# A change to a kernel

A Trainium2 kernel in raw Bass. Each change is traced through the code before it is run; then its result is given, and at the end why.

## The inputs

From the reference program:

~~~python
kernel_name = 'mk_gnn_preln_d1_gnn_r16_8da1f6'
~~~

The reference program's inputs, by name, type and shape:

~~~text
x: float32 [6250, 64]
src: int32 [206250]
dst: int32 [206250]
edge_attr_64: float32 [206250, 64]
L0_gnn_enc_node_w: float32 [64, 64]
L0_gnn_enc_node_b: float32 [64]
L0_gnn_enc_edge_w: float32 [64, 64]
L0_gnn_enc_edge_b: float32 [64]
L0_gnn_ln_g: float32 [4, 64]
L0_gnn_ln_b: float32 [4, 64]
L0_gnn_mlp1_w: float32 [4, 64, 128]
L0_gnn_mlp1_b: float32 [4, 128]
L0_gnn_mlp_ln_g: float32 [4, 128]
L0_gnn_mlp_ln_b: float32 [4, 128]
L0_gnn_mlp2_w: float32 [4, 128, 64]
L0_gnn_mlp2_b: float32 [4, 64]
L0_gnn_t: float32 [4]
~~~

## The kernel

This version passes the check below. Parts that the changes do not touch are left out, as marked.

~~~python
import concourse.bass as bass
from concourse import mybir
from contextlib import ExitStack
N_NODES = 6250
N_EDGES = 206250
C = 64
BANK = 512
C2 = 2 * C
LAYERS = 4
P = 128
STREAMS = 4
LANES = 32
N = 256
W = 2 * N
BLOCKS = N // LANES
CHUNKS = 202
PAIRS = CHUNKS // 2
N2 = 2 * N
W2 = 2 * W
QUADS = CHUNKS // 4
SLOT_PAIRS = (QUADS + 1, QUADS)
assert CHUNKS % 4 == 2
QUARTER = CHUNKS * N
SHARE = -(-N_EDGES // STREAMS)
LAST_EDGE = SHARE - (CHUNKS - 1) * N - 1
LAST_BLOCKS = LAST_EDGE // LANES + 1
LAST = LAST_BLOCKS * LANES
assert 0 <= LAST_EDGE < N
EDGE_ROWS = STREAMS * QUARTER
COLS = EDGE_ROWS // P
assert COLS * P == EDGE_ROWS and EDGE_ROWS >= N_EDGES
RUN = N2 + 1
# ... lines 33 to 38 stand in the diff
GROUPS = TILES // GROUP
assert GROUPS * GROUP == TILES
WIDTHS = (4, 7, 7, 7, 7, 7, 6, 4)
NODE_GROUPS = len(WIDTHS)
FIRST = tuple(sum(WIDTHS[:i]) for i in range(NODE_GROUPS))
assert sum(WIDTHS) == TILES and max(WIDTHS) <= GROUP
FIND = 512
FIND_BLOCKS = EDGE_ROWS // FIND
SEEK = TILES + 2
# ... lines 48 to 55 left out
MARK_TILES = 2 * LANES
HEADS = 2 * LANES
# ... lines 58 to 62 left out
def build_program(nc, x, src, dst, dst_blocks, few, ids, attr, enc_w, edge_w, w1, w2, rows, columns, final_row, consts, out):
# ... lines 64 to 67 left out
    ds = bass.ds
# ... lines 69 to 71 left out
    marks_v = marks.rearrange("k (b j a i) -> a j k b i", b=2, j=LANES, a=P // LANES)
# ... lines 73 to 77 left out
    resets_v = resets.rearrange("(g q) n -> g (q n)", g=STREAMS).rearrange("g (m n) -> m g n", n=N2)
    tracks_v = tracks.rearrange("(a m p w) o -> m a p (w o)", a=TRACK_PARTS, m=PAIRS, w=TRACK)
    ctx = ExitStack()
    with ctx:
        def sb(name, shape, dt=f32):
            return ctx.enter_context(nc.sbuf_tensor(name, shape, dt))
        def sem(name):
            return ctx.enter_context(nc.semaphore(name))
# ... lines 86 to 129 left out
        gathered = [sb(f"gathered{u}", [P, W2]) for u in range(2)]
        edges = [sb(f"edges{u}", [P, EDGE_COLS]) for u in range(2)]
# ... lines 132 to 134 left out
        idx_all = sb("idx_all", [P, CHUNKS * BLOCKS], i32)
        idx_s = [sb(f"idx_s{u}", [P, 2 * BLOCKS], i32) for u in range(2)]
        reset_s = [edges[u][:, W2:EDGE_COLS].bitcast(bf16) for u in range(2)]
        track = [sb(f"track{u}", [P, TRACK]) for u in range(2)]
        message = [track[u][:, 0:2 * RUN] for u in range(2)]
        maxima = [track[u][:, 2 * RUN:4 * RUN] for u in range(2)]
        decay = [sb(f"decay{s}", [P, W]) for s in range(2)]
        run = [sb(f"run{s}", [P, 2 * W]) for s in range(2)]
        rows_out = [sb(f"rows_out{u}", [P, 2 * 2 * W]) for u in range(2)]
# ... lines 144 to 182 left out
        psum = ctx.enter_context(nc.psum_tensor("psum", [P, 8 * BANK], f32))
        logit = [psum[:, BANK * s:BANK * s + W] for s in range(2)]
        weight = [psum[:, BANK * (2 + s):BANK * (2 + s) + W] for s in range(2)]
        wmsg = psum[:, 4 * BANK:4 * BANK + W]
        made_ps = psum[:, 5 * BANK:5 * BANK + W]
        turned = [psum[:, BANK * (6 + s):BANK * (6 + s) + W] for s in range(2)]
# ... lines 189 to 200 left out
        lack_ps = conv_ps[0:ONES, C2:2 * C2]
        enc_ps = [conv_ps, psum[:, 4 * BANK:4 * BANK + GROUP * C]]
        const_in = sem("const_in")
        params_in = sem("params_in")
        x_in = sem("x_in")
        dst_in = sem("dst_in")
        seek_in = sem("seek_in")
        empty_out = sem("empty_out")
        attr_in = [sem(f"attr_in{s}") for s in range(2)]
        idx_in = sem("idx_in")
        idx_ready = sem("idx_ready")
        edges_in = [sem(f"edges_in{u}") for u in range(2)]
        rows_in = [sem(f"rows_in{i}") for i in range(4)]
        set_up = sem("set_up")
        made = sem("made")
        columns_ready = sem("columns_ready")
        prepare_steps = sem("prepare_steps")
        mix_ready = sem("mix_ready")
        mixed = sem("mixed")
        weights_ready = sem("weights_ready")
        resets_made = sem("resets_made")
        resets_out = sem("resets_out")
        reset_in = [sem(f"reset_in{s}") for s in range(2)]
        product_done = sem("product_done")
        product_copied = sem("product_copied")
        product_out = [sem(f"product_out{u}") for u in range(2)]
        turn_done = sem("turn_done")
        summed = sem("summed")
        message_done = sem("message_done")
        logit_done = sem("logit_done")
        scanned = sem("scanned")
# ... lines 232 to 234 left out
        weighted = sem("weighted")
        accumulated = sem("accumulated")
        rows_ready = sem("rows_ready")
# ... lines 238 to 295 left out
        out_ready = sem("out_ready")
        out_stored = sem("out_stored")
        block = ctx.enter_context(nc.Block())
        def wait(eng, s, count):
            if not (isinstance(count, int) and count <= 0):
                eng.wait_ge(s, count)
        def hold(eng, passed, s, count):
            if not (isinstance(count, int) and count <= 0):
                eng.wait_ge(s, count)
# ... lines 305 to 324 stand in the diff
            return pairs[:, :].rearrange("p (t m) -> p t m", m=2)[:, :, 0]
        def halves(columns):
            return columns.rearrange("p (q w) -> p q w", q=2)
        def pairs_before(layer, j, u):
            return SLOT_PAIRS[u] * layer + j
        def table_stores(layer):
            return 16 * (GROUPS + NODE_GROUPS * layer)
        def all_layers(eng, body):
            body(0)
            with eng.Fori(1, LAYERS) as layer:
                body(layer)
# ... lines 336 to 343 left out
        def tiles(i, width):
            return slice(FIRST[i] * width, (FIRST[i] + WIDTHS[i]) * width)
        @block.sync
        def _(sp):
# ... lines 348 to 354 left out
            def load_resets(m, u):
                sp.dma_start(made_resets[u],
                             resets_v[m].unsqueeze(1).to_broadcast([STREAMS, LANES, N2])).then_inc(reset_in[u], 16)
# ... lines 358 to 361 left out
            def load_edges(m, u):
                sp.dma_start(edges[u][:, :], edge_rows[m]).then_inc(edges_in[u], 16)
# ... lines 364 to 371 left out
            sp.dma_start(columns_s[:, :], columns).then_inc(columns_in, 16)
# ... lines 373 to 386 left out
                store_products(u, 0, u)
            for u in range(2):
                sp.wait_ge(product_out[u], 16)
                load_edges(u, u)
                load_resets(2 + u, u)
            with sp.Fori(0, GROUPS) as g:
                sp.wait_ge(enc["z"], g + 1)
                sp.dma_start(table_v[:, ds(g * GROUP, GROUP), :],
                             tab[:, ds(g * GROUP * C, GROUP * C)].rearrange("p (t c) -> p t c", c=C)).then_inc(table_out, 16)
# ... lines 396 to 403 stand in the diff
                    after = u if known and m + 2 >= PAIRS else m + 2
                    if isinstance(layer, int):
                        if not known or m + 2 < PAIRS:
                            sp.wait_ge(product_out[u], 16 * (j + 2))
                        if not known or m + LEAD + 1 < PAIRS:
                            load_resets(m + LEAD + 1, u)
                        if not known or m + LEAD < PAIRS:
                            store_products(m + LEAD, j + 1 + u, 1 - u)
                        if not known or m + LEAD + 2 < PAIRS:
                            load_attr(m + LEAD + 2, 1 - u)
# ... lines 414 to 425 stand in the diff
                        for a in range(P // LANES):
                            for k in range(TARGETS):
                                sp.dma_start(marks_v[a, :, k], mark_turned[LANES * a:LANES * a + LANES, MARK_TILES * k:MARK_TILES * k + MARK_TILES]
                                             .rearrange("p (b i) -> p b i", i=LANES)).then_inc(marks_out, 16)
                pair_quads(sp, layer, pair, tail=LEAD + 2 if isinstance(layer, int) else 3)
                if isinstance(layer, int):
                    sp.wait_ge(marks_out, 16 * TARGETS * P // LANES)
                for i in range(NODE_GROUPS + 2):
                    if i < NODE_GROUPS:
                        wait(sp, hid_done, layer * NODE_GROUPS + i)
                        sp.dma_start(preT[MARKS:ONES, 0:WIDTHS[i] * P], marks[:, tiles(i, P)]).then_inc(marks_in, 16)
                    if i >= 2:
                        at = i - 2
                        sp.wait_ge(tab_ready, layer * NODE_GROUPS + at + 1)
                        sp.dma_start(table_v[:, FIRST[at]:FIRST[at] + WIDTHS[at], :],
                                     tab[:, tiles(at, C)].rearrange("p (t c) -> p t c", c=C)).then_inc(table_out, 16)
# ... lines 442 to 445 left out
            for u in range(2):
                sp.wait_ge(edges_in[u], 16 * (pairs_before(LAYERS, 0, u) + 1))
# ... lines 448 to 459 left out
            sp.wait_ge(resets_out, 16)
        @block.gpsimd
        def _(pool):
            for t in range(SEEK):
                hold(pool, pool_passed, block_found, t // GROUP + 1)
                if t >= GROUP:
                    hold(pool, pool_passed, *counts_until(t - GROUP))
                pool.indirect_dma_start(
                    found_rows[t % GROUP], None, dst_blocks,
# ... lines 469 to 481 stand in the diff
                            gathered[u][:, at:at + C], None, table,
                            bass.IndirectOffsetOnAxis(ap=idx_s[u][:, col:col + 1], axis=0)).then_inc(rows_in[i], 16)
                chunk_quads(pool, layer, chunk)
                for u in range(2):
                    hold(pool, pool_passed, track_stored[u], 16 * SLOT_PAIRS[u] * (layer + 1))
                if isinstance(layer, int):
                    pool.wait_ge(head_ready, 1)
                for i in range(4):
                    pool.indirect_dma_start(
                        head_parts[:, i:i + 1], None, tracks,
                        bass.IndirectOffsetOnAxis(ap=head_i[0:HEADS, i:i + 1], axis=0)).then_inc(heads_in, 16)
                for u in range(2):
                    hold(pool, pool_passed, rows_stored[u], 16 * SLOT_PAIRS[u] * (layer + 1))
                for i in range(2):
                    pool.indirect_dma_start(
                        head_rows[:, C2 * i:C2 * i + C2], None, state[0:EDGE_ROWS, :],
                        bass.IndirectOffsetOnAxis(ap=head_row_i[0:TARGETS, i:i + 1], axis=0)).then_inc(heads_in, 16)
                hold(pool, pool_passed, empty_out, 16)
                if isinstance(layer, int):
                    pool.wait_ge(end_ready, 1)
                for i in range(NODE_GROUPS):
                    if i >= 2:
                        hold(pool, pool_passed, pre_ready, layer * NODE_GROUPS + i - 1)
                    for tile in range(FIRST[i], FIRST[i] + WIDTHS[i]):
                        pool.indirect_dma_start(
                            ends[:, tile, :], None, state,
                            bass.IndirectOffsetOnAxis(ap=end_i[:, tile:tile + 1], axis=0)).then_inc(ends_part[i], 16)
            all_layers(pool, layer_body)
        @block.tensor
        def _(pe):
            def products(n, j, u, st):
                if st == 0:
                    pe.wait_ge(attr_in[u], 16 * (j + 1))
                wait(pe, product_copied, n)
                for q in range(2):
                    for half in range(2):
                        at, col = N2 * half + N * st, P * (2 * q + half)
                        last = pe.matmul(made_ps[:, N * q:N * q + N], edgew_s[:, col:col + P], attr_s[u][:, at:at + N],
# ... lines 520 to 559 left out
            def layer_body(layer):
                if isinstance(layer, int):
                    products(6, 1, 1, 0)
                    products(7, 1, 1, 1)
                    with pe.Fori(2, QUADS) as j:
                        for i in range(4):
                            products(4 * j + i, j, i // 2, i % 2)
                    for n in range(4 * QUADS, CHUNKS):
                        products(n, QUADS, 0, n % 2)
# ... lines 569 to 629 left out
        def _(act):
            def copy_products(u, st):
                act.activation(made_s[u][:, W * st:W * st + W], made_ps, ACT.Copy).then_inc(product_copied, 1)
# ... lines 633 to 638 left out
            def encode_norm(g):
                wait(act, enc["T"], g - 1)
                for i in range(GROUP):
                    t = g * GROUP + i
                    last = act.activation(pre[g % 2][:, C * i:C * i + C], x_s[:, C * t:C * t + C], ACT.Relu,
                                          bias=shift[:, t:t + 1], scale=rstd[:, t:t + 1])
                last.then_inc(enc["pre"], 1)
            def encode_copy(g):
                act.wait_ge(enc["T"], g + 1)
                wait(act, enc["mm"], g - 1)
                act.activation(encT[g % 2][0:C, :], encT_ps[g % 2], ACT.Copy).then_inc(enc["Tcopy"], 1)
            def encode_table(g):
                act.wait_ge(enc["mm"], g + 1)
                act.activation(tab[:, g * GROUP * C:(g + 1) * GROUP * C], enc_ps[g % 2], ACT.Copy).then_inc(enc["z"], 1)
# ... lines 653 to 677 left out
            for u in range(2):
                act.activation(idx_s[u][:, :], idx_all[:, 2 * BLOCKS * u:2 * BLOCKS * u + 2 * BLOCKS], ACT.Copy).then_inc(idx_ready, 1)
            for t in group_of(6):
                count_in_block(t)
            for n in range(4, 6):
                act.wait_ge(product_done, n + 1)
                act.wait_ge(product_out[0], 16)
                copy_products(0, n % 2)
# ... lines 686 to 735 stand in the diff
                    if isinstance(layer, int) and (not isinstance(k, int) or k + 2 * LEAD < CHUNKS):
                        if s == 0:
# ... lines 738 to 746 stand in the diff
                def copy_pre(i):
                    n = layer * NODE_GROUPS + i
                    act.wait_ge(preT_done, n + 1)
                    wait(act, hid_done, n)
                    act.activation(preT[0:C, 0:WIDTHS[i] * P], preT_ps[0:C, 0:WIDTHS[i] * P], ACT.Copy).then_inc(preT_copied, 1)
                def spread_hidden(i):
                    n = layer * NODE_GROUPS + i
                    act.wait_ge(hid_done, n + 1)
# ... lines 755 to 761 left out
                def scale_hidden(i):
# ... lines 763 to 765 left out
                    for j in range(WIDTHS[i]):
                        last = act.activation(norm[:, C2 * j:C2 * j + C2], hid_ps[:, C2 * j:C2 * j + C2], ACT.Copy,
                                              scale=rstd1[:, j:j + 1])
                    last.then_inc(norm_ready, 1)
                def relu_norm(i):
# ... lines 771 to 773 left out
                    act.activation(normT[:, 0:WIDTHS[i] * P], normT_ps[:, 0:WIDTHS[i] * P], ACT.Relu,
# ... lines 775 to 799 left out
        def _(v):
# ... lines 801 to 817 left out
            v.tensor_tensor(piece_bias[:, 4:6], piece_bias[:, 4:6], head_tmp[:, 0, :], ALU.mult).then_inc(seek_steps, 1)
            v.wait_ge(seek_steps, 5)
            v.tensor_scalar(piece_bias[:, :], piece_bias[:, :], BIG, -BIG, ALU.mult, ALU.add).then_inc(seek_steps, 1)
# ... lines 821 to 831 left out
            def count_in_blocks(group):
                for t in group:
# ... lines 834 to 836 left out
                    v.tensor_scalar(run[0][:, FIND * (done % 2):FIND * (done % 2) + FIND], found_rows[t % GROUP], seek[:, t:t + 1], 0.0, ALU.is_le, ALU.add,
                                    accum_out=found[:, 1, t:t + 1]).then_inc(counted, 1)
            def mark_resets():
# ... lines 840 to 845 left out
                v.tensor_scalar(resets_s[:, :], apart, -BIG, None, ALU.mult).then_inc(resets_made, 1)
                v.wait_ge(resets_made, 1)
            def prepare_mix(layer):
                v.tensor_scalar(t_col[:, :], columns_s[:, ds(layer * 6 + 4, 1)], 1.0, None, ALU.mult)
# ... lines 850 to 853 left out
            def prepare(layer):
                steps = 2 * layer
                v.memset(maxima[0][:, 0:1], -BIG)
                v.memset(maxima[0][:, RUN:RUN + 1], -BIG).then_inc(carry_ready, 1)
                hold(v, dve_passed, carry_ready, layer + 1)
                hold(v, dve_passed, params_in, 48 * (layer + 1))
                v.tensor_scalar(neg_beta[:, :], beta_row, -1.0, None, ALU.mult)
                v.tensor_scalar(mean_junk[:, 0:C], w2_s[:, 0:C], -1.0 / C, 0.0, ALU.mult, ALU.add, accum_out=neg_means[:, 0:1])
                v.tensor_scalar(mean_junk[:, C:C2], b2_row, -1.0 / C, 0.0, ALU.mult, ALU.add,
# ... lines 863 to 867 left out
                v.tensor_scalar(mean_junk[0:DEPTH, :], small_ps[0:DEPTH, 0:C2], -1.0 / C2, 0.0, ALU.mult, ALU.add,
# ... lines 869 to 886 left out
            v.scalar_tensor_tensor(shift[:, :], means(moments), -1.0, rstd[:, :], ALU.mult, ALU.mult).then_inc(enc["shift"], 1)
# ... lines 888 to 895 left out
            v.memset(run[1][:, :], 0.0).then_inc(set_up, 1)
# ... lines 897 to 906 left out
            for g in range(0, GROUPS, 2):
                signs = found[:, 1, GROUP * g:GROUP * g + GROUP]
                last = v.tensor_scalar(signs, signs, 0.5, FIND / 2.0, ALU.mult, ALU.add)
# ... lines 910 to 913 left out
            def find_ends():
                v.wait_ge(halves_ready, 2)
                upto_all = find_tmp[:, 0, :]
                upto, first, last_in, first_in, odd, even_at, odd_at, row, part, has = (find_tmp[:, i, 0:TILES] for i in range(10))
                v.scalar_tensor_tensor(upto_all, found[:, 0, :], float(FIND), found[:, 1, :], ALU.mult, ALU.add).then_inc(end_steps, 1)
                v.wait_ge(end_steps, 1)
                at, _, off, low, lane = (head_tmp[:, i, :] for i in range(5))
                v.tensor_scalar(at, upto_all[:, TILES:SEEK], q1, q3, ALU.max, ALU.min).then_inc(end_steps, 1)
                v.wait_ge(end_steps, 2)
                v.tensor_tensor(at, at, head_sign, ALU.mult).then_inc(end_steps, 1)
                v.wait_ge(end_steps, 3)
                v.tensor_tensor(at, at, head_off, ALU.add).then_inc(end_steps, 1)
                v.wait_ge(end_steps, 4)
                at_i, pair_i, low_i, lane_i, block_at = (head_place[:, i, :] for i in range(5))
                v.tensor_copy(at_i, at).then_inc(end_steps, 1)
                v.wait_ge(end_steps, 5)
                v.tensor_scalar(pair_i, at_i, 9, None, ALU.logical_shift_right)
                v.tensor_scalar(low_i, at_i, N2 - 1, None, ALU.bitwise_and)
                v.tensor_scalar(lane_i, at_i, LANES - 1, None, ALU.bitwise_and)
                v.tensor_scalar(block_at, at_i, 5, 2 * BLOCKS - 1, ALU.logical_shift_right, ALU.bitwise_and).then_inc(end_steps, 1)
                v.wait_ge(end_steps, 6)
                v.tensor_copy(at, pair_i)
                v.tensor_copy(low, low_i)
# ... lines 937 to 939 left out
                v.scalar_tensor_tensor(head_at[:, :], at[:, 0:1].to_broadcast([P, 4]), float(TRACK_ROWS * TRACK), head_base, ALU.mult, ALU.add)
                v.scalar_tensor_tensor(lane, lane, float(2 * BLOCKS), off, ALU.mult, ALU.add).then_inc(end_steps, 1)
                v.wait_ge(end_steps, 8)
                v.tensor_tensor(head_at[:, :], head_at[:, :], low[:, 0:1].to_broadcast([P, 4]), ALU.add)
                v.scalar_tensor_tensor(at, at, float(STREAMS * N2), lane, ALU.mult, ALU.add).then_inc(end_steps, 1)
                v.wait_ge(end_steps, 9)
                v.tensor_copy(head_i[:, :], head_at[:, :])
                v.tensor_tensor(at, at, head_row_base, ALU.add).then_inc(end_steps, 1)
                v.wait_ge(end_steps, 10)
                v.tensor_copy(head_row_i[:, :], at).then_inc(head_ready, 1)
                v.tensor_copy(has, shifted_s[:, TILES:2 * TILES]).then_inc(end_steps, 1)
                v.wait_ge(end_steps, 11)
                v.scalar_tensor_tensor(first, shifted_s[:, 0:TILES], float(FIND), has, ALU.mult, ALU.add)
# ... lines 953 to 956 left out
                v.tensor_scalar(first_in, first, q1, None, ALU.is_ge)
                v.tensor_tensor(has, upto, first, ALU.is_gt).then_inc(end_steps, 1)
# ... lines 959 to 961 left out
                v.scalar_tensor_tensor(first_in, first, q2, first_in, ALU.is_ge, ALU.add).then_inc(end_steps, 1)
                v.wait_ge(end_steps, 14)
                v.scalar_tensor_tensor(first_in, first, q3, first_in, ALU.is_ge, ALU.add)
                v.scalar_tensor_tensor(even_at, last_in, -float(SHARE), upto, ALU.mult, ALU.add)
                v.scalar_tensor_tensor(odd_at, last_in, float(SHARE), first, ALU.mult, ALU.subtract).then_inc(end_steps, 1)
# ... lines 967 to 969 left out
                v.scalar_tensor_tensor(odd_at, odd_at, float(SHARE), odd, ALU.add, ALU.mult).then_inc(end_steps, 1)
# ... lines 971 to 977 left out
                v.tensor_scalar(lane_i, at_i, LANES - 1, None, ALU.bitwise_and)
                v.tensor_scalar(block_at, at_i, 5, 2 * BLOCKS - 1, ALU.logical_shift_right, ALU.bitwise_and).then_inc(end_steps, 1)
# ... lines 980 to 984 left out
                v.scalar_tensor_tensor(row, odd, float(STREAMS * N2 // N2), last_in, ALU.mult, ALU.add)
                v.scalar_tensor_tensor(even_at, odd_at, float(2 * BLOCKS), even_at, ALU.mult, ALU.add)
                v.tensor_tensor(part, first_in, last_in, ALU.is_ge).then_inc(end_steps, 1)
                v.wait_ge(end_steps, 22)
                v.scalar_tensor_tensor(row, row, float(N2), even_at, ALU.mult, ALU.add)
                v.tensor_tensor(odd, first_in, last_in, ALU.is_lt).then_inc(end_steps, 1)
                v.wait_ge(end_steps, 23)
                v.tensor_tensor(odd, odd, has, ALU.mult)
                v.tensor_tensor(has, has, part, ALU.mult).then_inc(end_steps, 1)
                v.wait_ge(end_steps, 24)
                for k in range(TARGETS):
                    last = v.scalar_tensor_tensor(mark[:, MARK_TILES * k:MARK_TILES * k + TILES], first_in, float(k), odd,
                                                  ALU.is_equal, ALU.mult)
# ... lines 998 to 1000 left out
                v.scalar_tensor_tensor(row, row, -float(EMPTY_ROW), has, ALU.add, ALU.mult).then_inc(end_steps, 1)
                v.wait_ge(end_steps, 26)
                v.tensor_scalar(end_i[:, :], row, float(EMPTY_ROW), None, ALU.add).then_inc(end_ready, 1)
            def add_final():
                v.wait_ge(enc["pre"], GROUPS)
                v.tensor_tensor(x_s[:, :].rearrange("p (t c) -> p t c", c=C), x_s[:, :].rearrange("p (t c) -> p t c", c=C),
                                final_s[:, :].unsqueeze(1).to_broadcast([P, TILES, C]), ALU.add)
            def layer_body(layer):
# ... lines 1009 to 1080 stand in the diff
                    if at >= 2:
                        run_maxima(n - 2, *back(2))
                    turn_edges(n, j, i)
                    if at >= 4:
                        turn_sums(n - 4, *back(4))
                    if at >= 2:
                        differences(n - 2, back(2)[1], False)
                    if at >= 3:
                        weigh(n - 3, back(3)[1])
# ... lines 1090 to 1123 stand in the diff
                peak(CLOSE - 1)
                leave(CLOSE - 3)
                turn(CLOSE)
                sums(CLOSE - 2)
# ... lines 1128 to 1143 stand in the diff
                v.tensor_tensor(hv, hv, b2c_row[:, :].unsqueeze(1).to_broadcast([P, TILES, C]), ALU.add).then_inc(b2_added, 1)
                hold(v, dve_passed, heads_in, 96 * (layer + 1))
                v.scalar_tensor_tensor(head_m[:, :], head_parts[:, 0:2], t_col[0:HEADS, :], head_parts[:, 2:4], ALU.mult,
                                       ALU.max).then_inc(head_done, 1)
                v.wait_ge(tail_ps, layer + 1)
                def by_piece(columns):
                    return columns.rearrange("p (q g c) -> p g q c", q=2, c=LANES)
                def split(columns):
                    return columns.rearrange("p (g q c) -> p g q c", q=2, c=LANES)
                full = 4 * C
                v.tensor_tensor(split(merge_arg[:, 0:full]), by_piece(tails_ps[:, 0:2 * P]),
                                piece_bias[0:TARGETS, 0:4].unsqueeze(2).unsqueeze(3).to_broadcast([TARGETS, 4, 2, LANES]), ALU.add)
                v.tensor_tensor(split(merge_arg[:, full:6 * C]), by_piece(heads_ps),
                                piece_bias[0:TARGETS, 4:6].unsqueeze(2).unsqueeze(3).to_broadcast([TARGETS, 2, 2, LANES]),
# ... lines 1158 to 1165 left out
                for i in range(2):
                    v.tensor_tensor(split(merge_sum[:, PIECES * C * i:PIECES * C * i + full]),
                                    by_piece(tails_ps[:, 2 * P * (i + 1):2 * P * (i + 2)]), split(merge_arg[:, 0:full]), ALU.mult)
                last = v.tensor_tensor(merge_sum[:, :].rearrange("p (x k c) -> p x k c", x=2, c=C)[:, :, 4:6, :],
                                       head_rows[:, :].rearrange("p (k x c) -> p x k c", x=2, c=C),
                                       pieces[:, 4:6, :].unsqueeze(1).to_broadcast([TARGETS, 2, 2, C]), ALU.mult)
# ... lines 1172 to 1178 left out
                v.tensor_tensor(ratio[:, 0:C], merged[:, C:C2], ratio[:, C:C2], ALU.mult).then_inc(ratio_ready, 1)
# ... lines 1180 to 1196 left out
                def aggregate(i):
# ... lines 1198 to 1201 left out
                    v.tensor_tensor(q, rows[:, :, C:C2], q, ALU.mult).then_inc(quot_steps, 1)
# ... lines 1203 to 1209 left out
                def add_conv(i):
# ... lines 1211 to 1214 left out
                    v.tensor_tensor(quot_ps[:, 0:w * C].rearrange("p (t c) -> p t c", c=C),
                                    h[:, tiles(i, C)].rearrange("p (t c) -> p t c", c=C),
                                    gamma_ps.unsqueeze(1).to_broadcast([P, w, C]), ALU.mult).then_inc(weighed, 1)
# ... lines 1218 to 1220 left out
                def next_table(i):
# ... lines 1222 to 1226 left out
                    v.tensor_tensor(rows, rows, rstd2[:, 0:w].unsqueeze(2).to_broadcast([P, w, C]), ALU.mult).then_inc(scaled, 1)
# ... lines 1228 to 1243 left out
def kernel(**inputs):
# ... lines 1245 to 1259 left out
    at = [SHARE * i for i in range(STREAMS)]
    pieces = dst[[at[1] - 1, at[1], at[3] - 1, at[3], at[2] - 1, at[2]]]
    few = np.concatenate([dst[FIND - 1:-FIND:FIND], pieces])[None]
    ids = np.zeros((P, 3), np.int32)
    ids[:, 0:2] = dst[at[2]]
    ids[:LANES, 0] = dst[at[2] - 1]
    ids[:TARGETS, 2] = dst[[at[1] - 1, at[2], at[3]]]
# ... lines 1267 to 1269 left out
    windows = np.lib.stride_tricks.sliding_window_view(np.concatenate([dst, stream_end], axis=1), COLS + 1, axis=1)
    g = {k[len("L0_gnn_"):]: arr(k) for k in inputs if k.startswith("L0_gnn_")}
    wide = lambda a: np.broadcast_to(a[..., None, :], a.shape[:-1] + (P, a.shape[-1]))
    edge_w = np.zeros((2, C, 2, 2, STREAMS, LANES), np.float32)
    for i in range(2):
        for pair in range(2):
            edge_w[i, :, :, pair, 2 * pair + i, :] = g["enc_edge_w"].reshape(C, 2, LANES)
    lane = np.arange(P)
    first_head = lane < LANES
    both = lambda a, b: np.stack([a, b], axis=1)
# ... lines 1280 to 1282 left out
    consts = np.concatenate([
# ... lines 1284 to 1286 left out
        both(np.where(first_head, at[2] - 1, -at[2] - 1), full(-at[2] - 1)),
        both(full(N2), full(2 * N2)),
        (lane // TRACK_ROWS * PAIRS * TRACK_ROWS + lane % TRACK_ROWS)[:, None] * TRACK + RUN * np.arange(4)[None]],
        axis=1).astype(np.float32)
    following = lambda a: np.roll(a, -1, axis=0)
    incoming_beta = np.concatenate([np.zeros((1, C), np.float32), g["ln_b"][1:]])
    per_layer = lambda a: np.broadcast_to(a, (LAYERS, C))
    on_lanes = lambda a: np.tile(a.reshape(LAYERS, 2, LANES), (1, 1, STREAMS))
    on_channels = np.concatenate([incoming_beta, np.zeros((LAYERS, P - C), np.float32)], axis=1)
    columns = np.concatenate([
        on_lanes(incoming_beta), on_lanes(per_layer(g["enc_edge_b"])), wide(g["t"][:, None])[:, None, :, 0], on_channels[:, None]], axis=1)
    data = {
        "x": x.reshape(TILES, P, C).transpose(1, 0, 2).reshape(P, TILES * C),
        "src": src.reshape(STREAMS, CHUNKS, BLOCKS, LANES).transpose(0, 3, 1, 2).reshape(P, CHUNKS * BLOCKS),
# ... lines 1301 to 1304 left out
        "attr": attr.reshape(2, 2, PAIRS, N2, C).transpose(2, 1, 4, 0, 3).reshape(PAIRS, P, W2),
        "enc_w": np.concatenate([g["enc_node_w"], g["enc_node_b"][None]]),
        "edge_w": edge_w.reshape(P, 4 * P),
        "w1": np.concatenate([g["mlp1_w"], g["mlp1_b"][:, None]], axis=1),
        "w2": np.concatenate([g["mlp2_w"], g["mlp_ln_g"][:, :, None], g["mlp_ln_b"][:, :, None]], axis=2),
        "rows": np.concatenate([wide(following(g["ln_g"])), wide(following(g["ln_b"])), wide(g["mlp2_b"])], axis=2),
        "columns": columns.reshape(6 * LAYERS, P).T,
# ... lines 1312 to 1321 left out
~~~

## The check

Each version is built for the chip and then run in the instruction-level simulator with its race detector on. The run must end, and the outputs must be finite and agree with the reference within bounds. A version can fail by a data race, a semaphore race, a deadlock, NaN or inf, wrong values, a read of memory that it has not written, or a refusal by the build. The simulator fills memory that was never written with NaN and refuses most reads of bytes that still belong to an earlier tile.

## Change 1, to the kernel above

~~~diff
--- before.py
+++ after.py
@@ -33,6 +33,18 @@
 TRACK = 4 * RUN
 EDGE_COLS = W2 + N2 // 2
 CLOSE = CHUNKS - 9
+SPLIT = CHUNKS - 2
+HALF = N // 2
+STAGES = CHUNKS + 1
+def step_of(stage):
+    return stage if stage <= SPLIT else stage - 1
+def columns_of(stage):
+    if stage == SPLIT:
+        return 0, HALF
+    if stage == SPLIT + 1:
+        return HALF, N
+    return 0, LAST if stage == STAGES - 1 else N
+FULL = (0, N)
 LEAD = 3
 TILES = -(-N_NODES // P)
 GROUP = 7
@@ -305,20 +317,21 @@
                 eng.sem_inc(passed, 1)
         def chunk_quads(eng, layer, body, tail=2):
             for i in range(4):
-                body(layer * CHUNKS + i, i, 0, i, False)
+                body(layer * STAGES + i, i, 0, i, FULL)
             with eng.Fori(1, (CHUNKS - tail) // 4) as j:
                 for i in range(4):
-                    body(layer * CHUNKS + 4 * j + i, 4 * j + i, j, i, False)
-            for k in range(CHUNKS - tail, CHUNKS):
-                body(layer * CHUNKS + k, k, k // 4, k % 4, k == CHUNKS - 1)
+                    body(layer * STAGES + 4 * j + i, 4 * j + i, j, i, FULL)
+            for stage in range(CHUNKS - tail, STAGES):
+                k = step_of(stage)
+                body(layer * STAGES + stage, stage, k // 4, k % 4, columns_of(stage))
         def pair_quads(eng, layer, body, tail):
             for u in range(2):
-                body(layer * CHUNKS + 2 * u, u, 0, u)
+                body(layer * STAGES + 2 * u, u, 0, u)
             with eng.Fori(1, (PAIRS - tail) // 2) as j:
                 for u in range(2):
-                    body(layer * CHUNKS + 4 * j + 2 * u, 2 * j + u, j, u)
+                    body(layer * STAGES + 4 * j + 2 * u, 2 * j + u, j, u)
             for m in range(PAIRS - tail, PAIRS):
-                body(layer * CHUNKS + 2 * m, m, m // 2, m % 2)
+                body(layer * STAGES + 2 * m, m, m // 2, m % 2)
         def variances(pairs):
             return pairs[:, :].rearrange("p (t m) -> p t m", m=2)[:, :, 1]
         def means(pairs):
@@ -396,8 +409,8 @@
             store_products(2, 1, 0)
             load_attr(4, 0)
             def layer_body(layer):
-                def store_rows(n, m, u):
-                    sp.wait_ge(rows_ready, n + 2)
+                def store_rows(n, m, u, stages=2):
+                    sp.wait_ge(rows_ready, n + stages)
                     sp.dma_start(state_v[m], rows_out[u][:, :]).then_inc(rows_stored[u], 16)
                 def pair(n, m, j, u):
                     known = isinstance(j, int)
@@ -414,12 +427,13 @@
                     final = isinstance(m, int) and m == PAIRS - 1
                     if not (isinstance(m, int) and m == 0):
                         store_rows(n - 2, m - 1, 1 - u)
-                    sp.wait_ge(scanned, n + 2)
+                    stages = 3 if final else 2
+                    sp.wait_ge(scanned, n + stages)
                     if not final:
                         load_edges(after, u)
                     sp.dma_start(tracks_v[m], track[u][LANES:LANES + HEADS, :]).then_inc(track_stored[u], 16)
                     if final:
-                        store_rows(n, m, u)
+                        store_rows(n, m, u, stages)
                         load_edges(after, u)
                     if isinstance(layer, int) and isinstance(m, int) and m == 1:
                         sp.wait_ge(marks_ready, 1)
@@ -469,13 +483,13 @@
                     bass.IndirectOffsetOnAxis(ap=block_i[:, t:t + 1], axis=0)).then_inc(block_in[t % GROUP], 16)
             def layer_body(layer):
                 hold(pool, pool_passed, table_out, table_stores(layer))
-                def chunk(n, k, j, i, last):
+                def chunk(n, k, j, i, columns):
                     u, st = i // 2, i % 2
                     if st == 0:
                         hold(pool, pool_passed, idx_ready, PAIRS * layer + (2 if isinstance(k, int) and k == 0 else 2 * j + u + 1))
                     if not isinstance(k, int) or k >= 2:
                         hold(pool, pool_passed, turn_done, n - 1)
-                    for b in range(LAST_BLOCKS if last else BLOCKS):
+                    for b in range(columns[0] // LANES, columns[1] // LANES):
                         at = W * st + C * b
                         col = BLOCKS * st + b
                         pool.indirect_dma_start(
@@ -686,50 +700,50 @@
             def layer_body(layer):
                 def copy_idx(m, u):
                     act.activation(idx_s[u][:, :], idx_all[:, ds(m * 2 * BLOCKS, 2 * BLOCKS)], ACT.Copy).then_inc(idx_ready, 1)
-                def messages(n, j, i, width=N):
-                    s, u, st = i % 2, i // 2, i % 2
+                def messages(n, j, i, columns=FULL):
+                    (low, high), s, u, st = columns, i % 2, i // 2, i % 2
                     act.wait_ge(summed, n + 1)
                     if st == 0:
                         wait(act, track_stored[u], 16 * pairs_before(layer, j, u))
                     for q in range(2):
                         at = RUN * q + N * st
-                        last = act.activation(message[u][:, at:at + width], turned[s][:, N * q:N * q + width], ACT.Relu,
+                        last = act.activation(message[u][:, at + low:at + high], turned[s][:, N * q + low:N * q + high], ACT.Relu,
                                               bias=bias_col[:, q:q + 1])
                     last.then_inc(message_done, 1)
-                def logits(n, i, width=N):
-                    s, u, st = i % 2, i // 2, i % 2
+                def logits(n, i, columns=FULL):
+                    (low, high), s, u, st = columns, i % 2, i // 2, i % 2
                     act.wait_ge(message_done, n + 1)
-                    act.activation(halves(logit[s])[:, :, 0:width], halves(message[u])[:, :, N * st:N * st + width], ACT.Copy,
+                    act.activation(halves(logit[s])[:, :, low:high], halves(message[u])[:, :, N * st + low:N * st + high], ACT.Copy,
                                    scale=t_col[:, :]).then_inc(logit_done, 1)
-                def clip(n, i, width=N):
-                    s = i % 2
-                    source, down_by, up_by = (halves(a)[:, :, 0:width] for a in (logit[s], decay[s][:, :], weight[s]))
+                def clip(n, i, columns=FULL):
+                    (low, high), s = columns, i % 2
+                    source, down_by, up_by = (halves(a)[:, :, low:high] for a in (logit[s], decay[s][:, :], weight[s]))
                     act.wait_ge(diff_done, n + 1)
                     act.activation(down_by, source, ACT.Relu, scale=-1.0)
                     act.activation(up_by, source, ACT.Relu).then_inc(relu_done, 1)
-                def exponents(n, i, width=N):
-                    s = i % 2
-                    down_by, up_by = (halves(a)[:, :, 0:width] for a in (decay[s][:, :], weight[s]))
+                def exponents(n, i, columns=FULL):
+                    (low, high), s = columns, i % 2
+                    down_by, up_by = (halves(a)[:, :, low:high] for a in (decay[s][:, :], weight[s]))
                     act.wait_ge(relu_done, n + 1)
                     act.activation(down_by, down_by, ACT.Exp, scale=-1.0)
                     act.activation(up_by, up_by, ACT.Exp, scale=-1.0).then_inc(exps_done, 1)
-                def chunk(n, k, j, i, last):
+                def chunk(n, k, j, i, columns):
                     s, u = i % 2, i // 2
                     begun = not isinstance(k, int) or k >= 2
                     if isinstance(k, int) and k >= CLOSE:
                         if k == CLOSE:
                             clip(n - 2, i)
                             exponents(n - 2, i)
-                        clip(n - 1, (i + 3) % 4)
-                        exponents(n - 1, (i + 3) % 4)
-                        messages(n, j, i, LAST if last else N)
+                        clip(n - 1, step_of(k - 1) % 4, columns_of(k - 1))
+                        exponents(n - 1, step_of(k - 1) % 4, columns_of(k - 1))
+                        messages(n, j, i, columns)
                     else:
                         if begun:
                             clip(n - 2, i)
                         messages(n, j, i)
                         if begun:
                             exponents(n - 2, i)
-                    logits(n, i, LAST if last else N)
+                    logits(n, i, columns)
                     if s == 1:
                         following = 2 * j + u + 2
                         copy_idx(u if isinstance(j, int) and following >= PAIRS else following, u)
@@ -738,9 +752,9 @@
                             act.wait_ge(product_out[1 - u], 16 * (j + 1 + u))
                         act.wait_ge(product_done, n + 2 * LEAD + 1)
                         copy_products(1 - u, s)
-                    if last:
-                        clip(n, i, LAST)
-                        exponents(n, i, LAST)
+                    if isinstance(k, int) and k == STAGES - 1:
+                        clip(n, i, columns)
+                        exponents(n, i, columns)
                 chunk_quads(act, layer, chunk, tail=CHUNKS - CLOSE + 1)
                 act.wait_ge(merge_args, layer + 1)
                 act.activation(merge_arg[:, :], merge_arg[:, :], ACT.Exp).then_inc(merge_exps, 1)
@@ -1009,72 +1023,74 @@
                 if not isinstance(layer, int):
                     prepare_mix(layer)
                     prepare(layer)
-                def rows_landed(layer, j, i):
+                def rows_landed(layer, j, i, high):
                     if i != (CHUNKS - 1) % 4:
-                        return 16 * BLOCKS * (pairs_before(layer, j, i // 2) + 1)
+                        return 16 * BLOCKS * pairs_before(layer, j, i // 2) + 16 * high // LANES
                     now = BLOCKS * QUADS + LAST_BLOCKS if isinstance(j, int) and j == QUADS else BLOCKS * (j + 1)
                     return 16 * (BLOCKS * QUADS + LAST_BLOCKS) * layer + 16 * now
-                def turn_edges(n, j, i, blocks=BLOCKS):
-                    s, u, st = i % 2, i // 2, i % 2
-                    v.wait_ge(rows_in[i], rows_landed(layer, j, i))
-                    v.transpose(turned[s].rearrange("p (q b e) -> p b q e", q=2, e=LANES)[:, 0:blocks],
-                                gathered[u][:, W * st:W * st + C * blocks]).then_inc(turn_done, 1)
-                def add_products(n, j, i, width=N):
-                    s, u, st = i % 2, i // 2, i % 2
+                def turn_edges(n, j, i, columns=FULL):
+                    (low, high), s, u, st = columns, i % 2, i // 2, i % 2
+                    first, end = low // LANES, high // LANES
+                    v.wait_ge(rows_in[i], rows_landed(layer, j, i, high))
+                    v.transpose(turned[s].rearrange("p (q b e) -> p b q e", q=2, e=LANES)[:, first:end],
+                                gathered[u][:, W * st + C * first:W * st + C * end]).then_inc(turn_done, 1)
+                def add_products(n, j, i, columns=FULL):
+                    (low, high), s, u, st = columns, i % 2, i // 2, i % 2
                     if st == 0:
                         v.wait_ge(edges_in[u], 16 * (pairs_before(layer, j, u) + 1))
                     v.wait_ge(turn_done, n + 1)
-                    sums = halves(turned[s])[:, :, 0:width]
-                    v.tensor_tensor(sums, sums, halves(edges[u][:, W * st:W * st + W])[:, :, 0:width], ALU.add).then_inc(summed, 1)
-                def run_maxima(n, j, i, width=N):
-                    s, u, st = i % 2, i // 2, i % 2
+                    sums = halves(turned[s])[:, :, low:high]
+                    v.tensor_tensor(sums, sums, halves(edges[u][:, W * st:W * st + W])[:, :, low:high], ALU.add).then_inc(summed, 1)
+                def run_maxima(n, j, i, columns=FULL):
+                    (low, high), s, u, st = columns, i % 2, i // 2, i % 2
                     v.wait_ge(logit_done, n + 1)
-                    carried = maxima[u] if st == 1 or (i == 0 and isinstance(j, int) and j == 0) else maxima[1 - u]
-                    carry_at = N if st == 1 else (0 if carried is maxima[u] else N2)
+                    carried = maxima[u] if st == 1 or low > 0 or (i == 0 and isinstance(j, int) and j == 0) else maxima[1 - u]
+                    carry_at = N * st + low if carried is maxima[u] else N2
                     if carried is not maxima[u]:
                         v.tensor_copy(halves(maxima[u])[:, :, 0], halves(carried)[:, :, N2])
                     for q in range(2):
                         at = RUN * q + N * st + 1
-                        last = v.tensor_tensor_scan(maxima[u][:, at:at + width], logit[s][:, N * q:N * q + width],
-                                                    reset_s[u][:, N * st:N * st + width],
+                        last = v.tensor_tensor_scan(maxima[u][:, at + low:at + high], logit[s][:, N * q + low:N * q + high],
+                                                    reset_s[u][:, N * st + low:N * st + high],
                                                     carried[:, RUN * q + carry_at:RUN * q + carry_at + 1], ALU.max, ALU.add)
                     last.then_inc(scanned, 1)
-                def differences(n, i, last, width=N):
-                    s = i % 2
+                def differences(n, i, last, columns=FULL):
+                    (low, high), s = columns, i % 2
                     u, st = i // 2, i % 2
-                    before = halves(maxima[u])[:, :, N * st:N * st + width]
-                    logits = halves(logit[s])[:, :, 0:width]
+                    before = halves(maxima[u])[:, :, N * st + low:N * st + high]
+                    logits = halves(logit[s])[:, :, low:high]
                     v.wait_ge(scanned, n + 1)
                     if last:
                         v.tensor_tensor(tails[:, 0:2], logits[:, :, LAST_EDGE], before[:, :, LAST_EDGE], ALU.max).then_inc(tail_steps, 1)
                         v.wait_ge(tail_steps, layer + 1)
                     v.tensor_tensor(logits, before, logits, ALU.subtract).then_inc(diff_done, 1)
-                def weigh(n, i, width=N):
-                    s, u, st = i % 2, i // 2, i % 2
+                def weigh(n, i, columns=FULL):
+                    (low, high), s, u, st = columns, i % 2, i // 2, i % 2
                     v.wait_ge(exps_done, n + 1)
-                    v.tensor_tensor(halves(wmsg)[:, :, 0:width], halves(message[u])[:, :, N * st:N * st + width],
-                                    halves(weight[s])[:, :, 0:width], ALU.mult).then_inc(weighted, 1)
-                def run_sums(n, i, first, width=N):
-                    s = i % 2
+                    v.tensor_tensor(halves(wmsg)[:, :, low:high], halves(message[u])[:, :, N * st + low:N * st + high],
+                                    halves(weight[s])[:, :, low:high], ALU.mult).then_inc(weighted, 1)
+                def run_sums(n, i, first, columns=FULL):
+                    (low, high), s = columns, i % 2
+                    carry = run[s][:, low - 1:] if low > 0 else run[1 - s][:, N - 1:]
                     if first:
                         wait(v, accumulated, n)
                     for q in range(2):
-                        v.tensor_tensor_scan(run[s][:, N * q:N * q + width], decay[s][:, N * q:N * q + width],
-                                             weight[s][:, N * q:N * q + width],
-                                             run[1 - s][:, N * q + N - 1:N * q + N], ALU.mult, ALU.add)
+                        v.tensor_tensor_scan(run[s][:, N * q + low:N * q + high], decay[s][:, N * q + low:N * q + high],
+                                             weight[s][:, N * q + low:N * q + high],
+                                             carry[:, N * q:N * q + 1], ALU.mult, ALU.add)
                     v.wait_ge(weighted, n + 1)
                     for q in range(2):
-                        last = v.tensor_tensor_scan(run[s][:, W + N * q:W + N * q + width], decay[s][:, N * q:N * q + width],
-                                                    wmsg[:, N * q:N * q + width], run[1 - s][:, W + N * q + N - 1:W + N * q + N],
+                        last = v.tensor_tensor_scan(run[s][:, W + N * q + low:W + N * q + high], decay[s][:, N * q + low:N * q + high],
+                                                    wmsg[:, N * q + low:N * q + high], carry[:, W + N * q:W + N * q + 1],
                                                     ALU.mult, ALU.add)
                     last.then_inc(accumulated, 1)
-                def turn_sums(n, j, i, blocks=BLOCKS):
-                    s, u, st = i % 2, i // 2, i % 2
+                def turn_sums(n, j, i, columns=FULL):
+                    (low, high), s, u, st = columns, i % 2, i // 2, i % 2
                     v.wait_ge(accumulated, n + 1)
                     if st == 0:
                         wait(v, rows_stored[u], 16 * pairs_before(layer, j, u))
-                    v.transpose(rows_out[u][:, 2 * W * st:2 * W * st + 2 * W].rearrange("p (b x c) -> p x b c", x=4, c=LANES)[:, :, 0:blocks],
-                                run[s][:, :].rearrange("p (x w) -> p x w", x=4)[:, :, 0:LANES * blocks]).then_inc(rows_ready, 1)
+                    v.transpose(rows_out[u][:, 2 * W * st:2 * W * st + 2 * W].rearrange("p (b x c) -> p x b c", x=4, c=LANES)[:, :, low // LANES:high // LANES],
+                                run[s][:, :].rearrange("p (x w) -> p x w", x=4)[:, :, low:high]).then_inc(rows_ready, 1)
                 def chunk(n, k, j, i):
                     at = k if isinstance(k, int) else CHUNKS
                     back = lambda d: (j if i >= d else j - 1, (i - d) % 4)
@@ -1090,34 +1106,34 @@
                     add_products(n, j, i)
                     if at >= 3:
                         run_sums(n - 3, back(3)[1], at == 3)
-                def here(k):
-                    return layer * CHUNKS + k, k // 4, k % 4
-                def width(k):
-                    return LAST if k == CHUNKS - 1 else N
-                def turn(k):
-                    turn_edges(*here(k), width(k) // LANES)
-                def add(k):
-                    add_products(*here(k), width(k))
-                def peak(k):
-                    run_maxima(*here(k), width(k))
-                    differences(layer * CHUNKS + k, k % 4, k == CHUNKS - 1, width(k))
-                def sums(k):
-                    n = layer * CHUNKS + k
+                def here(stage):
+                    k = step_of(stage)
+                    return layer * STAGES + stage, k // 4, k % 4
+                def turn(stage):
+                    turn_edges(*here(stage), columns_of(stage))
+                def add(stage):
+                    add_products(*here(stage), columns_of(stage))
+                def peak(stage):
+                    n, j, i = here(stage)
+                    run_maxima(n, j, i, columns_of(stage))
+                    differences(n, i, stage == STAGES - 1, columns_of(stage))
+                def sums(stage):
+                    n, j, i = here(stage)
                     v.wait_ge(accumulated, n)
-                    weigh(n, k % 4, width(k))
-                    run_sums(n, k % 4, False, width(k))
-                def leave(k):
-                    turn_sums(*here(k), width(k) // LANES)
+                    weigh(n, i, columns_of(stage))
+                    run_sums(n, i, False, columns_of(stage))
+                def leave(stage):
+                    turn_sums(*here(stage), columns_of(stage))
                 for i in range(4):
-                    chunk(layer * CHUNKS + i, i, 0, i)
+                    chunk(layer * STAGES + i, i, 0, i)
                 if isinstance(layer, int):
                     find_ends()
                     add_final()
                 with v.Fori(1, (CLOSE - 1) // 4) as j:
                     for i in range(4):
-                        chunk(layer * CHUNKS + 4 * j + i, 4 * j + i, j, i)
+                        chunk(layer * STAGES + 4 * j + i, 4 * j + i, j, i)
                 k = CLOSE - 1
-                chunk(layer * CHUNKS + k, k, k // 4, k % 4)
+                chunk(layer * STAGES + k, k, k // 4, k % 4)
                 sums(k - 2)
                 leave(k - 3)
                 peak(CLOSE - 2)
@@ -1128,16 +1144,16 @@
                 add(CLOSE)
                 sums(CLOSE - 1)
                 leave(CLOSE - 2)
-                for k in range(CLOSE + 1, CHUNKS):
+                for k in range(CLOSE + 1, STAGES):
                     peak(k - 1)
                     leave(k - 2)
                     turn(k)
                     add(k)
                     sums(k - 1)
-                peak(CHUNKS - 1)
-                leave(CHUNKS - 2)
-                sums(CHUNKS - 1)
-                leave(CHUNKS - 1)
+                peak(STAGES - 1)
+                leave(STAGES - 2)
+                sums(STAGES - 1)
+                leave(STAGES - 1)
                 sums_end = run[1][:, :].rearrange("p (x w) -> p x w", w=N)[:, :, LAST_EDGE]
                 v.tensor_copy(tails[:, 2:6], sums_end).then_inc(tail_ready, 1)
                 hv = h[:, :].rearrange("p (t c) -> p t c", c=C)
~~~

### Trace

**1. The diff, hunk by hunk.**
- Constants: SHARE = 51563, so LAST_EDGE = 51563 − 51456 − 1 = 106, LAST_BLOCKS = 4, LAST = 128, CLOSE = 193. New: SPLIT = 200, HALF = 128, STAGES = 203.
- `chunk_quads`/`pair_quads`: counters run by STAGES. Stages 200 and 201 are both chunk 200, columns (0,128) and (128,256). Stage 202 is chunk 201, columns (0,128).
- Sync: the final pair waits on `scanned` and `rows_ready` with +3.
- Pool: gathers by column range, on `rows_in[i]`, `gathered`, `turn_done`.
- ScalarE: messages, logits, clip and exponents by columns, on `turned`, `logit`, `weight`, `decay`, `track`.
- VectorE helpers: the same columns, `rows_landed` takes `high`, and carries can come from the same slot (`maxima[u]`, `run[s]`).
- VectorE tail: `here`, `turn`, `add`, `peak`, `sums`, `leave` go by stage, to 202.

**2. Counters.** With layer base 203·layer, stage 0 of layer 1 is n = 203, after stages 0 to 202 have each incremented once. Pair m = 100 has n = 200; `sp.wait_ge(scanned, n + stages)` asks 203, all stages. Its `store_rows(n - 2, m - 1, 1 - u)` asks `rows_ready` 200, stages 0 to 199, which are pairs 0 to 99. Both counts are right. In layer 0, `product_done, n + 2 * LEAD + 1` is used only for stages below 196, before the split, so n still equals the chunk.

**3. Slots.** Stage 200: k = 200, i = 0, s = 0, u = 0, st = 0. Stage 201: the same i, s, u and st. Stage 202: i = 1, s = 1, u = 0, st = 1. Two adjacent stages now share one slot, so every alternation by s or i needs testing.

**4. Maxima.** Stage 200 copies column 0 from `maxima[1]` and scans into columns 1..128. Stage 201 has low > 0, so it carries from `maxima[0]` at 128 and writes 129..256. Stage 202 carries from 256. `differences` of each stage waits `scanned, n + 1` before the next scan, so each carry is written first. Closed.

**5. Run sums.** Stage 201: `carry = run[s][:, low - 1:]`, indexed at N·q and W + N·q, gives columns 127, 383, 639 and 895, the last columns of stage 200. `sums` waits `accumulated, n` before reading them. Stage 202 reads `run[0]` at 255 + N·q, the ends of stage 201. `leave(200)` reads columns 0..127 while stage 201 writes 128..255. Closed.

**6. Does sharing PSUM banks collide?** turned[0] is bank 6. ScalarE `messages(200)` reads it; VectorE's `turn(201)` writes it. `turn(201)` follows `peak(200)`, which waits `logit_done` for stage 200, and `logits` waits `message_done`. Bank 6 is free by then.

logit[0] is bank 0: ScalarE's stage 201 runs `clip(n - 1, ...)` first, which waits `diff_done` for stage 200, so VectorE has left bank 0 before `logits(201)` writes.

weight[0] is bank 2: `clip(201)` waits `diff_done` of stage 201, raised in `peak(201)`, which VectorE issues after `sums(200)`. The Trainium skill gives VectorE's queue as strict FIFO, and `peak(201)` also passes a wait on its own scans. The decay columns written there are disjoint from stage 200's. No collision is apparent.

**7. Operands.** `turned[s]...[:, first:end]` takes 4 of 8 blocks, and `gathered[u][:, 256:512]` supplies 4·64 columns. `rows_out` takes `[:, :, 4:8]` against `run[s]` 128:256 in each of four parts. These are the kind of partial views LAST already needed, offset by whole blocks; dtypes are unchanged.

**8. Gather addressing.** Stage 200 issues b = 0..3 and stage 201 b = 4..7, with `at = W * st + C * b`: columns 0..255 and then 256..511 of `gathered[0]`. The index columns are 0..3 and 4..7 of `idx_s[0]`. ScalarE's next `copy_idx` into slot 0 runs at stage 202, where s = 1, after `summed` for it, hence after the gathers. Nothing is overwritten early.

**9. rows_in counts.** Chunks with i = 0 number 51 per layer, 8 gathers each. In layer 0, before chunk 200, `rows_in[0]` stands at 16·8·50 = 6400. `turn(200)` waits `16 * BLOCKS * pairs_before(layer, j, i // 2) + 16 * high // LANES` = 6400 + 64 = 6464. `turn(201)` waits 6400 + 128 = 6528. The totals agree with the increments. For i = 1, stage 202 waits 16·(8·50 + 4) = 6464, also equal.

**10. Can stage 201's gathers help meet stage 200's wait?** Both stages use `.then_inc(rows_in[i], 16)` with i = 0. Pool's gate is `hold(pool, pool_passed, turn_done, n - 1)`. For stage 201 of layer 0 it is `turn_done >= 200`, met once stages 0 to 199 are turned. It does not ask for stage 200's turn, which would be count 201. The other hold, on `idx_ready`, asks 2·50 + 0 + 1 = 101 for both stages and orders nothing between them.

So after `turn(199)` Pool may issue four gathers on `rows_in[0]` while the four of stage 200, issued after `turn(198)`, are still in flight. VectorE then does `add(199)`, `sums(198)`, `peak(199)` and `leave(198)` before `turn(200)` waits for 6464. By then up to 128 increments are outstanding against a wait for 64.

**11. Does the queue order save it?** All eight are indirect DMAs from Pool. The Trainium skill's DMA page states that the 16 engines finish independently, that nothing orders DMAs across them, and that two DMAs in flight on one semaphore let a lower wait pass on the later one's early increments; it asks for one semaphore per in-flight slot. Hence 6464 can be reached by some increments of stage 201 with part of stage 200 missing, and `turn(200)` could read blocks 0..3 of `gathered[0]` before they land.

Eight gathers in one ordinary chunk share a semaphore too, but their wait is for the full total, which cannot pass early.

**12. Was the overlap excluded before?** Chunk n + 4 is the next user of `rows_in[i]`, and its hold needs `turn_done >= n + 3`, so chunk n was already turned. With stages 200 and 201 adjacent on i = 0 the distance falls from four to one, while the gate allows a lead of two. The separation is lost only here. Stage 202 uses `rows_in[1]`, whose previous user, stage 197, was turned long before.

**13. Remaining sync.** The repeated st == 0 waits (`track_stored`, `edges_in`, `rows_stored`) ask the same values twice and pass. No wait is above what is produced, so no deadlock shows. The body of `hold` past its first lines is not fully printed; the lines seen give no extra gate.

**14. Weighing.** Carries, counts and PSUM banks hold. The fault is the shared `rows_in[0]`: the wait for 6464 can be met by different increments, on a path every layer takes. The early read of `gathered[0]` follows from it and could be named a data race instead, but the semaphore is the root and is met at the wait itself. The forecast is a semaphore race.

Verdict before the run: it fails with a semaphore race (chance of passing: 8 in 100).

### Result

The version failed with a semaphore race.

~~~text
SemaphoreRace: DVE (I-4877) waits for semaphore $112 rows_in0 >= 6464, which can be met by Pool (I-1118) (incremented it to 6416), Pool (I-1121) (incremented it to 6432), Pool (I-1124) (incremented it to 6448), Pool (I-1127) (incremented it to 6464) and also by Pool (I-1134) (incremented it to 6480), Pool (I-1137) (incremented it to 6496), Pool (I-1140) (incremented it to 6512), Pool (I-1143) (incremented it to 6528): on hardware the wait may pass after either.
~~~

## Trying a fix

Step 10 found this fault. The wait for `rows_in0 >= 6464` is stage 200's in `turn_edges`; the increments to 6416 through 6464 are its four gathers, and those to 6480 through 6528 are stage 201's. A repair must order stage 201's gathers after that wait; asking `turn_done` for one more does so and changes no count.

~~~diff
--- before.py
+++ after.py
@@ -489,5 +489,5 @@
                         hold(pool, pool_passed, idx_ready, PAIRS * layer + (2 if isinstance(k, int) and k == 0 else 2 * j + u + 1))
                     if not isinstance(k, int) or k >= 2:
-                        hold(pool, pool_passed, turn_done, n - 1)
+                        hold(pool, pool_passed, turn_done, n if columns[0] > 0 else n - 1)
                     for b in range(columns[0] // LANES, columns[1] // LANES):
                         at = W * st + C * b
~~~

In layer 0 stage 201 now asks `turn_done` for 201, which `turn(200)` raises after its wait for 6464, so later increments cannot meet that wait. The turn needs only stage 200's gathers, so no cycle of waits arises. Gather totals stay the same, and no space or semaphore is added. The cost is a lost overlap of the two gather groups. The remaining risk is a second fault in the split that the first one hid; carries and banks look sound, so passing is likely. Chance of passing: 86 in 100.

The patched version passed the check.

The pass confirms that stage 201's gathers no longer meet stage 200's wait; the patched version was not run on a chip. It cures the fault but adds more order than needed. Stage 201's gathers now start only after stage 200's turn, so the overlap of the two halves' gathers is given up, while the split of the later steps stays. A separate semaphore for the second half could keep that overlap. So the try is too strict where it says that a repair must order these gathers after the wait. On the shared semaphore they would also be safe once ordered after the four increments that the wait counts.

## Why change 1 failed

The deciding rule comes from the message and from the Trainium skill's DMA page: DMAs in flight together on one semaphore can let the lower wait pass early. Before the change, within a layer, the next user of a gather semaphore came four chunks later, and its gate on `turn_done` already covered the earlier chunk's turn.

A chip could be harmed too. The DMA page reports stale data in this pattern, and `turn(200)` could transpose `gathered[0]` before every block landed. This was not run on a chip.

The trace in hindsight. Step 10 decided it: Pool's gate for stage 201 does not include stage 200's own turn. The counts of step 9, the rule of step 11 and, within a layer, the earlier protection in step 12 hold as well. At a layer's end step 12 is too broad: the next user of `rows_in[0]` after chunk 200 is chunk 0 of the next layer, and the `turn_done` hold is skipped for `k < 2`. There Pool's hold on `table_out` stands at the start of the layer instead.

Step 13 is wrong on one point: the end of `hold` is printed, as the context line `eng.sem_inc(passed, 1)` that opens the diff's hunk at line 305. That line adds no gate, so the step's conclusion stands.

The result does not test the closures of steps 4 to 8 by itself, but the patched version keeps those lines and passed. No second fault showed.

To carry over. When a loop stage is split into two that keep the same slot's DMA semaphore, check whether the second half's DMAs are ordered after the first half's wait, or after the increments that this wait counts. If they are ordered after neither, that partial count can be filled by the other half's DMAs, and the halves need separate semaphores, one of these two orders, or a first wait that is for the full total of both halves.
